# A change to a kernel

A Trainium2 kernel in raw Bass. Each change is traced through the code before it is run; then its result is given, and at the end why.

## The inputs

From the reference program:

~~~python
kernel_name = 'mk_prb_d2_jaxref_r8_9daaf6'
~~~

The reference program's inputs, by name, type and shape:

~~~text
L0_attn_encodings: float32 [8, 512, 128]
L0_attn_attn_w: float32 [384, 128]
L0_attn_attn_b: float32 [384]
L0_attn_out_w: float32 [128, 128]
L0_attn_out_b: float32 [128]
L0_ffn_w_fc: float32 [512, 128]
L0_ffn_b_fc: float32 [512]
L0_ffn_w_proj: float32 [128, 512]
L0_ffn_b_proj: float32 [128]
L1_attn_Wq: float32 [128, 128]
L1_attn_Wkv: float32 [256, 128]
L1_attn_Wo: float32 [128, 128]
L1_ffn_Wg: float32 [8, 128, 512]
L1_ffn_Wu: float32 [8, 128, 512]
L1_ffn_Wd: float32 [8, 512, 128]
~~~

## The kernel

This version passes the check below. Parts that the changes do not touch are left out, as marked.

~~~python
from contextlib import ExitStack
import numpy as np
import concourse.bass as bass
from concourse import mybir
F32 = mybir.dt.float32
F32R = mybir.dt.float32r
BF16 = mybir.dt.bfloat16
U32 = mybir.dt.uint32
ALU = mybir.AluOpType
ACT = mybir.ActivationFunctionType
AX = mybir.AxisListType
B, N, D = 8, 512, 128
HEADS, HD = 16, 8
EXPERTS = 8
P = 128
NT = N // P
STEPS = EXPERTS * B
FFN = 512
NC = FFN // P
QBLK = 32
PARTS = 3
PLANES, HALVES = 2, 2
HEADS_A_QUAD = PLANES * HALVES
# ... lines 24 to 30 stand in the diff
IMAGE_SLOTS = (((0, 2), (0, 1)), ((1,), (2,)))
RH, LAG = 4, 3
NEG = -1.0e30
# ... lines 34 to 36 left out
TINY = 2.0 ** -126
# ... lines 38 to 51 stand in the diff
    def __init__(self, eng, sem):
        self.eng, self.sem, self.n = eng, sem, 0
    def inc(self, ins):
        self.n += 1
        return ins.then_inc(self.sem, 1)
# ... lines 57 to 94 stand in the diff
    for c in range(HEADS_A_QUAD):
        j, r = c // HALVES, c % HALVES
        v = ((g // QUADS_A_BATCH * NT + kb) * HEADS + HEADS_A_QUAD * (g % QUADS_A_BATCH) + c) * (HD + 1)
        at = EXP_AT[n] + EXP_WIDTH[n] * r + col
        ins = nc.tensor.matmul(pv_bank[VW * c:VW * c + HD + 1, N - w:N], V[:, v:v + HD + 1],
                               E[:, (PLANES * g + j) % slots, at:at + w], start=kb == 0, stop=kb == NT - 1)
    return ins
def maxima(nc, bank, mask, mx, g, n, r, j):
    for kb, col in UNITS[n]:
        w = width(kb)
        part = bank[:, col:col + w]
        ins = nc.vector.tensor_tensor_reduce(part, part, mask[:, N - w:N], 1.0, NEG, ALU.add, ALU.max,
# ... lines 107 to 113 stand in the diff
    return nc.vector.scalar_tensor_tensor(neg_part(nm, 1), mx[:, g % 2, :, :], -1.0, neg_part(nm, 0).bitcast(F32), ALU.mult, ALU.subtract)
def keep_causal(nc, E, n):
    blocks = E[:, EXP_AT[n]:EXP_AT[n] + HALVES * EXP_WIDTH[n]].rearrange("p (r c) -> p r c", r=HALVES)
    part, pattern = blocks[:, :, 0:P * len(UNITS[n])], [[0, HALVES], [0, len(UNITS[n])], [1, P]]
# ... lines 118 to 124 stand in the diff
    with ExitStack() as keep:
        def sb(name, shape, dt=F32):
            return keep.enter_context(nc.sbuf_tensor(name, shape, dt))
        ident, identb, identr, mask = sb("ident", [P, P]), sb("identb", [P, P], BF16), sb("identr", [P, P], F32R), sb("mask", [P, N], BF16)
        pairs = [keep.enter_context(nc.psum_tensor(f"bank_pair{i}", [P, 2, N], F32)) for i in range(3)]
        banks = [pairs[i // 2][:, i % 2, :] if i < 6 else keep.enter_context(nc.psum_tensor(f"bank{i}", [P, N], F32)) for i in range(8)]
# ... lines 131 to 137 stand in the diff
        attend_moe(nc, xT, acc, (wg, wu, wd), pairs, banks, (identr, mask, V, nm), stacks, st_d, o_d[1])
        finish(nc, xs, acc, ident, sel, banks, wo1, o_d[1], out)
def order_of_projections():
    first, second = [(QUADS_A_BATCH * b - 5, 0, b) for b in range(B)], [(QUADS_A_BATCH * b + 9, 1, b) for b in range(B)]
    return {(layer, b): m for m, (_, layer, b) in enumerate(sorted(first + second))}
def units_in_order():
    order = []
    for g in range(FIRST, QUADS + 7):
        b, u = g // QUADS_A_BATCH, g % QUADS_A_BATCH
        def put(unit, wanted):
            if wanted:
# ... lines 149 to 155 stand in the diff
        put(("Q", 0, b + 2), u == 3 and 0 <= b + 2 < B)
        scores_and_keys(1)
        put(("X", 1, b - 2), u == 1 and 0 <= b - 2 < B)
# ... lines 159 to 172 stand in the diff
    with ExitStack() as ctx:
        def sb(name, shape, dt=F32):
            return ctx.enter_context(nc.sbuf_tensor("l0_" + name, shape, dt))
        def sem(name):
            return ctx.enter_context(nc.semaphore("l0_" + name))
        ident, identr, mask, V, nm, sel = consts
# ... lines 179 to 182 left out
        E, O, ms = sb("E", [P, SLOTS_E, COLS]), sb("O", [P, 2, N]), sb("ms", [MAXIMA, 2, N])
        mx = sb("mx", [P, 2, NT, HEADS_A_QUAD])
# ... lines 185 to 188 left out
        stats, mv = [sb(f"stats{i}", [P, NT, 6]) for i in range(2)], [sb(f"mv{i}", [P, NT, 2]) for i in range(2)]
        veps, rstd = [sb(f"veps{i}", [P, NT]) for i in range(2)], [sb(f"rstd{i}", [P, NT]) for i in range(2)]
# ... lines 191 to 197 stand in the diff
        TILE, XB = 0, 1
        amax, magic = sb("amax", [P, 2, 16]), sb("magic", [P, 2, 16])
        shifted, quant = sb("shifted", [P, 2, 512]), sb("quant", [P, 2, 512], BF16)
        xqT, gelu, hqT = sb("xqT", [P, N], BF16), sb("gelu", [P, NT, FFN]), sb("hqT", [P, NC, P], BF16)
# ... lines 202 to 207 left out
        ident_set, set_up, pool_step, rows_set, rows_in = (sem(n) for n in ("ident_set", "set_up", "pool_step", "rows_set", "rows_in"))
        bias_split, bias_out, bias_in, bqs_ready = (sem(n) for n in ("bias_split", "bias_out", "bias_in", "bqs_ready"))
# ... lines 210 to 212 left out
        xmagic_ready, xshifted_ready, xquant_ready, xq_turned, xqT_ready = (
            sem(n) for n in ("xmagic_ready", "xshifted_ready", "xquant_ready", "xq_turned", "xqT_ready"))
        qk_ready, qk32_ready, hi_ready, lo_ready = (sem(n) for n in ("qk_ready", "qk32_ready", "hi_ready", "lo_ready"))
        parts_out = sem("parts_out0"), sem("parts_out1")
        vals_ready, V_set = [sem(f"vals_ready{i}") for i in range(2)], [sem(f"V_set{i}") for i in range(2)]
        h_ready, gelu_ready = sem("h_ready"), sem("gelu_ready")
        magic_ready, shifted_ready, quant_ready, q_turned, qT_ready, y_ready, y_added = (
            sem(n) for n in ("magic_ready", "shifted_ready", "quant_ready", "q_turned", "qT_ready", "y_ready", "y_added"))
        at_in, den_in, rden_ready, rden_out, share_in, atT_ready, ao_ready, x1_ready, xhi_ready, xlo_ready = (
            sem(n) for n in ("at_in", "den_in", "rden_ready", "rden_out", "share_in", "atT_ready", "ao_ready", "x1_ready", "xhi_ready", "xlo_ready"))
        stack_in, o_out = [sem(f"stack_in{i}") for i in range(STACKS)], [sem(f"o_out{i}") for i in range(2)]
        mrow_in, pv_set, neg_ready, nm_ready, mT_ready, mrow_ready = (
            sem(n) for n in ("mrow_in", "pv_set", "neg_ready", "nm_ready", "mT_ready", "mrow_ready"))
        S_ready, S_used, T_ready, exp_done = sem("S_ready"), sem("S_used"), sem("T_ready"), sem("exp_done")
        masked, pv_done, O_copied = sem("masked"), sem("pv_done"), sem("O_copied")
        pv_bank, C_bank = banks[6], banks[7]
# ... lines 229 to 241 stand in the diff
            return 0 <= b < B
# ... lines 243 to 245 left out
        def in_range(g):
            return 0 <= g < QUADS
        def tile_of(g):
            return g - 1 if 0 <= g - 1 < NT * B else None
        block = ctx.enter_context(nc.Block())
        @block.sync
        def _(sp):
# ... lines 253 to 260 left out
                     (out_bias[0:1, :], bpj_in), (out_bias[1:2, :], bo_in), (wo[:, :], wo_in)]
# ... lines 262 to 272 stand in the diff
                sp.wait_ge(bias_out, 16)
# ... lines 274 to 285 stand in the diff
                    sp.wait_ge(rden_out, 16 * (y + 1))
                    sp.dma_start(share[:, :], rden_d[y].unsqueeze(1).to_broadcast([HEADS, HD, N])).then_inc(share_in, 16)
# ... lines 288 to 296 stand in the diff
                    store_parts(1, b - 2, 0)
                if in_range(g + 3):
                    if g > 0:
                        sp.wait_ge(T_ready, UNITS_A_QUAD * g)
                    if (g + 3) % QUADS_A_BATCH == 0:
# ... lines 302 to 308 stand in the diff
                        sp.wait_ge(done, 16 * (QUADS_A_BATCH // 2) * (y + 1))
# ... lines 310 to 327 left out
        def _(pool):
# ... lines 329 to 348 left out
            def shift_tile(q):
                pool.wait_ge(magic_ready, WQ + q + 1)
                shift(gelu[:, q % NT, :].rearrange("p (g k) -> p g k", k=QBLK), TILE, shifted_ready)
            def lo(layer, b, i):
                m = turn_of[layer, b]
                pool.wait_ge(hi_ready, 2 * m + i + 1)
                nc.gpsimd.tensor_tensor(q_k_lo[:, m % 2, i, :], qk32[:, i, :], q_k_hi[:, m % 2, i, :].bitcast(F32), ALU.subtract).then_inc(lo_ready, 1)
# ... lines 356 to 365 left out
            def causal(g, n):
                pool.wait_ge(exp_done, UNITS_A_QUAD * g + n + 1)
# ... lines 368 to 380 stand in the diff
                nc.gpsimd.memset(V[:, :].rearrange("p (h d) -> p h d", d=HD + 1)[:, :, HD:HD + 1], 1.0).then_inc(set_up, 1)
                nc.gpsimd.memset(nm[:, :, :].bitcast(F32), 0.0).then_inc(set_up, 1)
            def sel_setup():
                nc.gpsimd.memset(sel[:, :, :], 0.0).then_inc(set_up, 1)
                for block in range(4):
                    pool.wait_ge(set_up, 5 + block)
                    nc.gpsimd.affine_select(out=sel[:, :, :], in_=sel[:, :, :], compare_op=ALU.not_equal, fill=1.0, base=-2 * HEADS * block,
                                            pattern=[[-HEADS, 2], [-1, HEADS], [0, HD]], channel_multiplier=1).then_inc(set_up, 1)
# ... lines 389 to 406 stand in the diff
                    x_lo(y2)
# ... lines 408 to 414 stand in the diff
                if u == 1 and ok(a):
# ... lines 416 to 426 left out
        def _(dve):
# ... lines 428 to 434 left out
            def unshift(buf, done):
                nc.vector.tensor_tensor(
                    quant[:, buf, :].rearrange("p (g k) -> p g k", k=QBLK),
                    shifted[:, buf, :].rearrange("p (g k) -> p g k", k=QBLK),
                    magic[:, buf, :].unsqueeze(2).to_broadcast([P, 16, QBLK]), ALU.subtract).then_inc(done, 1)
            def magic_weight(src, m):
                if m > 0:
# ... lines 442 to 448 stand in the diff
                dve.wait_ge(shifted_ready, m + 1)
# ... lines 450 to 502 left out
            def add_attention(y):
                x_b = xs[:, bass.ts(y, N)]
                dve.wait_ge(ao_ready, y + 1)
                dve.wait_ge(y_added, NT * (y + 1))
                nc.vector.tensor_tensor(x_b, bank_of("A", 1, y), x_b, ALU.add).then_inc(x1_ready, 1)
            def maxima_of(g, n):
# ... lines 509 to 523 stand in the diff
                    dve.wait_ge(mT_ready, g)
# ... lines 525 to 546 left out
            for g, b, u in steps():
                a, y1, y2, q = b + 2, b - 1, b - 2, tile_of(g)
# ... lines 549 to 560 stand in the diff
                    normalize(0, a)
# ... lines 562 to 569 left out
                if q is not None:
# ... lines 571 to 580 stand in the diff
                    statistics(0, a)
# ... lines 582 to 595 left out
        def _(act):
            def exp(g, n):
                at_col, w, pair = EXP_AT[n % 3], EXP_WIDTH[n % 3], PLANES * g + n // 3
                act.wait_ge(T_ready, UNITS_A_QUAD * g + n + 1)
                if n % 3 == 0 and pair >= SLOTS_E:
                    act.wait_ge(pv_done, (pair - SLOTS_E) // PLANES + 1)
                nc.scalar.activation(E[:, pair % SLOTS_E, at_col:at_col + HALVES * w].rearrange("p (r c) -> p r c", r=HALVES),
                                     pair_of("T", g, n)[:, :, 0:w], ACT.Exp).then_inc(exp_done, 1)
            def outputs(g):
                act.wait_ge(pv_done, g + 1)
                if g > 1:
                    act.wait_ge(o_out[g % 2], 16 * (g // 2))
                nc.scalar.activation(O[:, g % 2, :], pv_bank[:, :], ACT.Copy).then_inc(O_copied, 1)
# ... lines 609 to 613 left out
            def copy_xT(layer, b):
# ... lines 615 to 620 left out
                if layer == 1:
                    nc.scalar.activation(xT[0][:, bass.ts(b, N)], bank_of("X", layer, b), ACT.Copy).then_inc(xhi_ready, 1)
# ... lines 623 to 629 stand in the diff
                bank = bank_of("QK"[i], layer, b)
# ... lines 631 to 641 left out
                nc.scalar.activation(q_k_hi[:, m % 2, i, :], bank, func, **args).then_inc(hi_ready, 1)
            def values(y):
# ... lines 644 to 653 stand in the diff
            def copy_tile(q):
# ... lines 655 to 662 left out
                act.dma_start(to, source).then_inc(w_in, 16)
# ... lines 664 to 704 stand in the diff
        @block.tensor
        def _(pe):
            def begin(*unit):
# ... lines 708 to 714 stand in the diff
                        if g + 1 == 0:
# ... lines 716 to 743 stand in the diff
                pe.wait_ge(nm_ready, g + 1)
                for t in range(NT):
                    ins = nc.tensor.matmul(bank[0:MAXIMA, bass.ts(t, P)], nm[:, t, :], identr[:, :], start=True, stop=True)
                ins.then_inc(mT_ready, 1)
            def PV(g, kb):
                if kb == 0:
# ... lines 750 to 755 stand in the diff
                        pe.wait_ge(pv_set, 1)
# ... lines 757 to 759 left out
            def turn_input(layer, b):
                pe.wait_ge(xn_ready[layer], b + 1)
                begin("X", layer, b)
                bank = bank_of("X", layer, b)
                for t in range(NT):
                    ins = nc.tensor.transpose(bank[:, bass.ts(t, P)], xn[layer][:, t, :], ident[:, :])
                ins.then_inc(tr_ready[layer], 1)
            def queries(layer, b):
                if layer == 0 and b == 0:
                    pe.wait_ge(w0_in, 16 * FIRST_LOADS)
                pe.wait_ge(xnT_ready[layer], b + 1)
                begin("Q", layer, b)
                nc.tensor.matmul(bank_of("Q", layer, b), wq[layer][:, :], xnT[layer][:, :], start=True, stop=True).then_inc(qk_ready, 1)
# ... lines 773 to 799 left out
# ... lines 800 to 819 stand in the diff
# ... lines 820 to 823 left out
            def project_attention(y):
                pe.wait_ge(atT_ready, y + 1)
                begin("A", 1, y)
                bank = bank_of("A", 1, y)
                for t in range(NT):
                    ins = nc.tensor.matmul(bank[:, bass.ts(t, D)], atT[:, bass.ts(t, P)], wo[:, :], start=True, stop=True)
                ins.then_inc(ao_ready, 1)
            pe.wait_ge(ident_set, 4)
            for g, b, u in steps():
                a, y1, y2, q = b + 2, b - 1, b - 2, tile_of(g)
# ... lines 834 to 874 stand in the diff
def attend_moe(nc, xT, acc, experts, pairs, banks, consts, stacks, st_d, o_d):
    wg_in, wu_in, wd_in = experts
    with ExitStack() as ctx:
        def sb(name, shape, dt=F32):
            return ctx.enter_context(nc.sbuf_tensor("a1_" + name, shape, dt))
        def sem(name):
            return ctx.enter_context(nc.semaphore("a1_" + name))
        identr, mask, V, nm = consts
        E = sb("E", [P, SLOTS_E, COLS])
        mx = sb("mx", [P, 2, NT, HEADS_A_QUAD])
        O, ms, warm = sb("O", [P, 2, N]), sb("ms", [MAXIMA, 2, N]), sb("warm", [P, 1])
# ... lines 886 to 889 left out
        stack_in, o_out = [sem(f"stack_in{i}") for i in range(STACKS)], [sem(f"o_out{i}") for i in range(2)]
        mrow_in = sem("mrow_in")
        pv_set, neg_ready, nm_ready, mT_ready, mrow_ready = (
            sem(n) for n in ("pv_set", "neg_ready", "nm_ready", "mT_ready", "mrow_ready"))
        S_ready, S_used, T_ready, exp_done = sem("S_ready"), sem("S_used"), sem("T_ready"), sem("exp_done")
        masked, pv_done, O_copied = sem("masked"), sem("pv_done"), sem("O_copied")
        acc_set, w_in, w_hi_ready, w_lo_ready = sem("acc_set"), sem("w_in"), sem("w_hi_ready"), sem("w_lo_ready")
        g_ready, u_ready, tanh_ready, silu_ready, h_ready = (
            sem(n) for n in ("g_ready", "u_ready", "tanh_ready", "silu_ready", "h_ready"))
        h_hi_ready, h_lo_ready, acc_ready, acc_added = (sem(n) for n in ("h_hi_ready", "h_lo_ready", "acc_ready", "acc_added"))
        def in_range(g):
            return 0 <= g < QUADS
        T_banks, S_banks, pv_bank, g_bank, u_bank, d_bank = pairs[0], banks[2:4], banks[4], banks[5], banks[6], banks[7]
        M_bank = S_banks[0]
        block = ctx.enter_context(nc.Block())
# ... lines 905 to 936 left out
            def lo(q):
                pool.wait_ge(h_hi_ready, q + 1)
                nc.gpsimd.tensor_tensor(h_lo[:, q % RH, :], h[:, q % RH, :], h_hi[:, q % RH, :].bitcast(F32),
                                        ALU.subtract).then_inc(h_lo_ready, 1)
# ... lines 941 to 944 left out
            def causal(g, n):
                pool.wait_ge(exp_done, UNITS_A_QUAD * g + n + 1)
                keep_causal(nc, E[:, (PLANES * g + n // 3) % SLOTS_E, :], n % 3).then_inc(masked, 1)
# ... lines 948 to 960 left out
        def _(act):
# ... lines 962 to 978 left out
            def exp(g, n):
                at, w, pair = EXP_AT[n % 3], EXP_WIDTH[n % 3], PLANES * g + n // 3
                act.wait_ge(T_ready, UNITS_A_QUAD * g + n + 1)
                if n % 3 == 0 and pair >= SLOTS_E:
                    act.wait_ge(pv_done, (pair - SLOTS_E) // PLANES + 1)
                nc.scalar.activation(E[:, pair % SLOTS_E, at:at + HALVES * w].rearrange("p (r c) -> p r c", r=HALVES),
                                     T_banks[:, :, 0:w], ACT.Exp).then_inc(exp_done, 1)
            def outputs(g):
                act.wait_ge(pv_done, g + 1)
                if g > 1:
                    act.wait_ge(o_out[g % 2], 16 * (g // 2))
                nc.scalar.activation(O[:, g % 2, :], pv_bank[:, :], ACT.Copy).then_inc(O_copied, 1)
# ... lines 991 to 1011 left out
            outputs(QUADS - 1)
# ... lines 1013 to 1023 stand in the diff
# ... lines 1024 to 1058 left out
                        negations(g + 1)
# ... lines 1060 to 1068 stand in the diff
                if here:
                    if m == 0:
# ... lines 1071 to 1089 stand in the diff
                pe.wait_ge(nm_ready, g + 1)
                for t in range(NT):
                    ins = nc.tensor.matmul(M_bank[0:MAXIMA, bass.ts(t, P)], nm[:, t, :], identr[:, :], start=True, stop=True)
                ins.then_inc(mT_ready, 1)
            def PV(g, kb):
                if kb == 0:
                    pe.wait_ge(masked, UNITS_A_QUAD * (g + 1))
                    if g > 0:
                        pe.wait_ge(O_copied, g)
                ins = values_by_probs(nc, pv_bank, V, E, g, kb, SLOTS_E)
                if kb == NT - 1:
                    ins.then_inc(pv_done, 1)
# ... lines 1102 to 1152 left out
        def sb(name, shape, dt=F32):
            return ctx.enter_context(nc.sbuf_tensor("f_" + name, shape, dt))
# ... lines 1155 to 1162 left out
        block = ctx.enter_context(nc.Block())
# ... lines 1164 to 1215 left out
def kernel(L0_attn_encodings, L0_attn_attn_w, L0_attn_attn_b, L0_attn_out_w, L0_attn_out_b, L0_ffn_w_fc, L0_ffn_b_fc,
# ... lines 1217 to 1223 stand in the diff
    arrays = {
# ... lines 1225 to 1240 left out
~~~

## The check

Each version is built for the chip and then run in the instruction-level simulator with its race detector on. The run must end, and the outputs must be finite and agree with the reference within bounds. A version can fail by a data race, a semaphore race, a deadlock, NaN or inf, wrong values, a read of memory that it has not written, or a refusal by the build. The simulator fills memory that was never written with NaN and refuses most reads of bytes that still belong to an earlier tile.

## Change 1, to the kernel above

~~~diff
--- before.py
+++ after.py
@@ -24,7 +24,7 @@
 QUADS_A_BATCH = HEADS // HEADS_A_QUAD
 QUADS = QUADS_A_BATCH * B
 SLOTS = 3
-SLOT_ROWS, MROWS = SLOTS * HD, 4
+SLOT_ROWS, MROWS = SLOTS * HD, 2
 ROWS = SLOT_ROWS + MROWS
 HALF, GROUP = P // 2, P // 4
 MAXIMA = HEADS_A_QUAD * 2
@@ -38,14 +38,15 @@
 VW = 32
 UNITS = [[(0, 0)], [(1, 128), (3, 0)], [(2, 0)]]
 UNITS_A_QUAD = PLANES * len(UNITS)
+SCORE_ORDER = (3, 4, 5, 0, 1, 2)
 SCORES = HALVES * UNITS_A_QUAD
 EXP_WIDTH = (512, 512, 256)
 EXP_AT = (0, 1024, 2048)
 COLS = 2560
 SLOTS_E = 3
-STACKS, STACKS_A_BUFFER = 4, 2
+STACKS = 4
 FIRST, WQ, FIRST_LOADS, SMALL_LOADS, PART_STORES = -7, 2, 4, 14, 16 * 6
-STACK_LOADS, MAX_LOADS = 16 * HALVES, 16 * HALVES
+STACK_LOADS, MAX_LOADS = 16 * HEADS_A_QUAD, 16 * MROWS
 def width(kb):
     return N - P * kb
 class Steps:
@@ -57,38 +58,36 @@
     def ready(self):
         self.eng.wait_ge(self.sem, self.n)
         self.eng.nop(nofuse=True)
-def row_of(g, r):
-    return HALF * r + GROUP * (g % STACKS_A_BUFFER)
-def buffer_of(stacks, g):
-    return stacks[g // STACKS_A_BUFFER % len(stacks)]
+def row_of(r, j):
+    return HALF * r + GROUP * j
 def load_stacks(sp, stacks, st_d, g, done):
-    image, st = st_d[g // QUADS_A_BATCH, g % QUADS_A_BATCH], buffer_of(stacks, g)
-    for r in range(HALVES):
-        row = row_of(g, r)
-        sp.dma_start(st[row:row + SLOT_ROWS, :, :, :].bitcast(F32), image[SLOT_ROWS * r:SLOT_ROWS * (r + 1)]).then_inc(done, 16)
+    image, st = st_d[g // QUADS_A_BATCH, g % QUADS_A_BATCH], stacks[g % STACKS]
+    for head in range(HEADS_A_QUAD):
+        row = GROUP * head
+        sp.dma_start(st[row:row + SLOT_ROWS, :, :].bitcast(F32), image[head]).then_inc(done, 16)
 def load_maxima(sp, stacks, ms, g, done):
-    st = buffer_of(stacks, g)
-    for r in range(HALVES):
-        row = row_of(g, r) + SLOT_ROWS
-        rows = ms[MROWS * r:MROWS * (r + 1), g % 2, :].unsqueeze(1).to_broadcast([MROWS, PLANES, N])
-        sp.dma_start(st[row:row + MROWS, :, 0, :].bitcast(F32), rows).then_inc(done, 16)
+    st = stacks[g % STACKS]
+    for part in range(MROWS):
+        rows = ms[HEADS_A_QUAD * part:HEADS_A_QUAD * (part + 1), g % 2, :]
+        sp.dma_start(st[SLOT_ROWS + part:P:GROUP, 0, :].bitcast(F32), rows).then_inc(done, 16)
 def store_outputs(sp, o_d, O, g, done):
     b, u = g // QUADS_A_BATCH, g % QUADS_A_BATCH
     sp.dma_start(o_d[b, HEADS_A_QUAD * u:HEADS_A_QUAD * (u + 1)].rearrange("c k n -> (c k) n"), O[:, g % 2, :]).then_inc(done, 16)
 def spread(nc, bank, sel, rden, b):
     rows = slice(2 * HEADS * (b // 2), 2 * HEADS * (b // 2 + 1))
     return nc.tensor.matmul(bank[:, :], sel[rows, b % 2, :], rden[rows, :], start=True, stop=True)
-def scores(nc, bank, stacks, g, r, block, first, last):
-    j, t, col = block
-    w, st, rows = P * (t + 1), buffer_of(stacks, g), slice(row_of(g, r), row_of(g, r) + SLOT_ROWS)
-    return nc.tensor.matmul(bank[:, col:col + w], st[rows, j, 0, bass.ts(t, P)], st[rows, j, 1, 0:w], start=first, stop=last)
-def keys_by_queries(nc, bank, stacks, g, r, j, block):
+def scores(nc, bank, st, r, j, block, first, last):
     kb, col = block
-    w, st, rows = width(kb), buffer_of(stacks, g), slice(row_of(g, r), row_of(g, r) + ROWS)
-    return nc.tensor.matmul(bank[:, col:col + w], st[rows, j, 1, bass.ts(kb, P)], st[rows, j, 0, N - w:N], start=True, stop=True)
-def keep_warm(nc, pair, identb, mask):
-    for r in range(HALVES):
-        nc.tensor.matmul(pair[:, r, :], identb[:, :], mask[:, :], start=True, stop=True)
+    t, w, rows = NT - 1 - kb, width(kb), slice(row_of(r, j), row_of(r, j) + SLOT_ROWS)
+    return nc.tensor.matmul(bank[:, col:col + w], st[rows, 0, bass.ts(t, P)], st[rows, 1, 0:w], start=first, stop=last)
+def keys_by_queries(nc, bank, st, r, j, block):
+    kb, col = block
+    w, rows = width(kb), slice(row_of(r, j), row_of(r, j) + ROWS)
+    return nc.tensor.matmul(bank[:, col:col + w], st[rows, 1, bass.ts(kb, P)], st[rows, 0, N - w:N], start=True, stop=True)
+def keep_warm(nc, bank, identr):
+    columns = identr[:, :].unsqueeze(1).to_broadcast([P, NT, P])
+    for _ in range(2):
+        nc.tensor.matmul(bank[:, :], identr[:, :], columns, start=True, stop=True)
 def values_by_probs(nc, pv_bank, V, E, g, kb, slots):
     n, col = next((n, col) for n, unit in enumerate(UNITS) for block, col in unit if block == kb)
     w = width(kb)
@@ -107,7 +106,7 @@
                                              mx[:, g % 2, NT - 1 - kb, PLANES * r + j:PLANES * r + j + 1])
     return ins
 def neg_part(nm, part):
-    return nm[:, :, :].rearrange("p t (h c) -> p t h c", h=HEADS_A_QUAD)[:, :, :, part]
+    return nm[:, :, HEADS_A_QUAD * part:HEADS_A_QUAD * (part + 1)]
 def negate(nc, nm, mx, g):
     return nc.vector.tensor_scalar(neg_part(nm, 0), mx[:, g % 2, :, :], -1.0, None, ALU.mult)
 def negate_rest(nc, nm, mx, g):
@@ -118,7 +117,7 @@
     return nc.gpsimd.affine_select(out=part, in_=part, compare_op=ALU.is_ge, fill=0.0, base=0, pattern=pattern, channel_multiplier=-1)
 def build(nc, x, wq0, wk0, wv0, bq0, bk0, bv0, wo0, bo0, w_fc, b_fc, w_proj, b_proj,
           wq1, wk1, wv1, wo1, wg, wu, wd, out):
-    st_d = nc.dram_tensor("stack_d", [B, QUADS_A_BATCH, HALVES * SLOT_ROWS, PLANES, 2, N], F32, kind="Internal").ap()
+    st_d = nc.dram_tensor("stack_d", [B, QUADS_A_BATCH, HEADS_A_QUAD, SLOT_ROWS, 2, N], F32, kind="Internal").ap()
     o_d = [nc.dram_tensor(f"o{layer}_d", [B, HEADS, VW, N], F32, kind="Internal").ap() for layer in range(2)]
     rden_d = nc.dram_tensor("rden_d", [B, HEADS, N], F32, kind="Internal").ap()
     fb_d = nc.dram_tensor("fc_bias_parts_d", [PARTS, FFN], BF16, kind="Internal").ap()
@@ -131,7 +130,7 @@
         V, nm = sb("V", [P, B * NT * HEADS * (HD + 1)]), sb("nm", [P, NT, MAXIMA], F32R)
         xs, sel = sb("xs", [P, B * N]), sb("sel", [P, 2, P])
         xT = sb("xT_hi", [P, B * N], F32R), sb("xT_lo", [P, B * N], F32R)
-        stacks = [sb(f"st{i}", [P, PLANES, 2, N], F32R) for i in range(STACKS // STACKS_A_BUFFER)]
+        stacks = [sb(f"st{i}", [P, 2, N], F32R) for i in range(STACKS)]
         layer0(nc, pairs, banks, (ident, identr, mask, V, nm, sel), identb, xs, xT, stacks, st_d, o_d[0], rden_d, fb_d,
                ((wq0, wk0, wv0, bq0, bk0, bv0), (wq1, wk1, wv1)), wo0, (x, w_fc, b_fc, w_proj, b_proj, bo0))
         acc = sb("acc", [P, B * N])
@@ -149,7 +148,7 @@
                 order.append(unit)
         def scores_and_keys(n):
             put(("S", g + 1, n), 0 <= g + 1 < QUADS)
-            put(("T", g, n), 0 <= g < QUADS)
+            put(("T", g - 1, n + 3) if n < 3 else ("T", g, n - 3), 0 <= (g - 1 if n < 3 else g) < QUADS)
         scores_and_keys(0)
         put(("V", 0, b + 1), u == 0 and 0 <= b + 1 < B)
         put(("K", 1, b - 2), u == 2 and 0 <= b - 2 < B)
@@ -159,14 +158,12 @@
         put(("V", 1, b - 2), u == 2 and 0 <= b - 2 < B)
         put(("K", 0, b + 2), u == 3 and 0 <= b + 2 < B)
         scores_and_keys(2)
+        put(("X", 0, b + 2), u == 2 and 0 <= b + 2 < B)
         scores_and_keys(3)
+        put(("A", 1, b - 1), u == 3 and 0 <= b - 1 < B)
         scores_and_keys(4)
         scores_and_keys(5)
-        put(("F", b, 0), u == 0 and 0 <= b < B)
-        put(("F", b, 1), u == 0 and 0 <= b < B)
         put(("Q", 1, b - 2), u == 1 and 0 <= b - 2 < B)
-        put(("X", 0, b + 2), u == 2 and 0 <= b + 2 < B)
-        put(("A", 1, b - 1), u == 3 and 0 <= b - 1 < B)
         put(("M", g + 1, 0), 0 <= g + 1 < QUADS)
     return order
 def layer0(nc, pairs, banks, consts, identb, xs, xT, stacks, st_d, o_d, rden_d, fb_d, weights, wo_in, ffn):
@@ -191,7 +188,7 @@
         xn, xnT = [sb(f"xn{i}", [P, NT, D]) for i in range(2)], [sb(f"xnT{i}", [P, N]) for i in range(2)]
         qk32 = sb("qk32", [P, 2, N])
         q_k_hi, q_k_lo = sb("q_k_hi", [P, 2, 2, N], F32R), sb("q_k_lo", [P, 2, 2, N], F32R)
-        st_rows = sb("st_rows", [MROWS, PLANES, N])
+        st_rows = sb("st_rows", [HEADS_A_QUAD, N])
         wfc, wpj = sb("wfc", [P, FFN], BF16), sb("wpj", [P, NC, D], BF16)
         bfc = sb("bfc", [PARTS, FFN], BF16)
         out_bias, ones, onesb = sb("out_bias", [2, D]), sb("ones", [2, P]), sb("onesb", [PARTS, P], BF16)
@@ -229,13 +226,14 @@
         order = units_in_order()
         place = {unit: i for i, unit in enumerate(order)}
         QT = C_bank[:, 0:N // 2].bitcast(BF16)
+        def h_bank(t):
+            return (pv_bank, C_bank)[t % 2]
         def pair_of(*unit):
             return pairs[place[unit] % 3]
         def bank_of(*unit):
             return pairs[place[unit] % 3][:, 0, :]
         def read_out(kind, i, n):
             return {"S": (S_used, UNITS_A_QUAD * i + n + 1), "T": (exp_done, UNITS_A_QUAD * i + n + 1), "M": (mrow_ready, i + 1),
-                    "F": (gelu_ready, 2 * i + n + 1),
                     "Q": (hi_ready, 2 * turn_of.get((i, n), 0) + 1), "K": (hi_ready, 2 * turn_of.get((i, n), 0) + 2),
                     "V": (V_set[i % 2], n + 1), "X": ((xnT_ready[0], xhi_ready)[i % 2], n + 1), "A": (x1_ready, n + 1)}[kind]
         def ok(b):
@@ -262,11 +260,10 @@
             for to, source in small:
                 sp.dma_start(to, source).then_inc(w_in, 16)
             load_x(1, B, x_rest_in)
-            sp.wait_ge(rows_set, 3)
-            for g in range(STACKS):
-                for r in range(HALVES):
-                    row = row_of(g, r) + SLOT_ROWS
-                    sp.dma_start(buffer_of(stacks, g)[row:row + MROWS, :, 1, :].bitcast(F32), st_rows[:, :, :]).then_inc(rows_in, 16)
+            sp.wait_ge(rows_set, 1)
+            for st in stacks:
+                for part in range(MROWS):
+                    sp.dma_start(st[SLOT_ROWS + part:P:GROUP, 1, :].bitcast(F32), st_rows[:, :]).then_inc(rows_in, 16)
             def bring_bias():
                 sp.wait_ge(bias_split, 1)
                 sp.dma_start(fb_d.rearrange("(o a) n -> o a n", o=1), bfc_parts[:, :, :]).then_inc(bias_out, 16)
@@ -274,12 +271,11 @@
                 sp.dma_start(bfc[:, :], fb_d).then_inc(bias_in, 16)
             def store_parts(layer, b, i):
                 m = turn_of[layer, b]
-                halves = st_d[b].rearrange("u (r s) j i n -> (u r) (s j) i n", r=HALVES)
+                heads = st_d[b].rearrange("u h s i n -> (u h) s i n")
                 for part, (parts, ready) in enumerate(((q_k_hi, hi_ready), (q_k_lo, lo_ready))):
                     sp.wait_ge(ready, 2 * m + i + 1)
                     for slot in IMAGE_SLOTS[part][i]:
-                        row = slot * HD * PLANES
-                        sp.dma_start(halves[:, row:row + HD * PLANES, i, :], parts[:, m % 2, i, :].bitcast(F32)).then_inc(parts_out[m % 2], 16)
+                        sp.dma_start(heads[:, HD * slot:HD * (slot + 1), i, :], parts[:, m % 2, i, :].bitcast(F32)).then_inc(parts_out[m % 2], 16)
             for g, b, u in steps():
                 y = b - 1
                 if u == 3 and ok(y):
@@ -288,9 +284,9 @@
                 if in_range(g):
                     sp.wait_ge(mrow_ready, g + 1)
                     load_maxima(sp, stacks, ms, g, mrow_in)
-                if in_range(g - 1):
-                    sp.wait_ge(O_copied, g)
-                    store_outputs(sp, o_d, O, g - 1, o_out[(g - 1) % 2])
+                if in_range(g - 2):
+                    sp.wait_ge(O_copied, g - 1)
+                    store_outputs(sp, o_d, O, g - 2, o_out[g % 2])
                 if u == 0 and ok(b + 1):
                     store_parts(0, b + 1, 1)
                 if u == 2 and ok(b - 2):
@@ -302,7 +298,7 @@
                         m = turn_of[0, (g + 3) // QUADS_A_BATCH]
                         sp.wait_ge(parts_out[m % 2], PART_STORES * (m // 2 + 1))
                     if g + 3 < STACKS:
-                        sp.wait_ge(rows_in, 16 * HALVES * STACKS)
+                        sp.wait_ge(rows_in, 16 * MROWS * STACKS)
                     load_stacks(sp, stacks, st_d, g + 3, stack_in[(g + 3) % STACKS])
                 if u == 1 and ok(y):
                     for done in o_out:
@@ -368,13 +364,7 @@
                 keep_causal(nc, E[:, (PLANES * g + n // 3) % SLOTS_E, :], n % 3).then_inc(masked, 1)
             def rest_of_setup():
                 nc.gpsimd.memset(mask[:, :], 0.0).then_inc(set_up, 1)
-                nc.gpsimd.memset(st_rows[:, :, :], 1.0).then_inc(rows_set, 1)
-                pool.wait_ge(rows_set, 1)
-                for plane in range(PLANES):
-                    part = st_rows[:, plane, :]
-                    pool.wait_ge(rows_set, plane + 1)
-                    nc.gpsimd.affine_select(out=part, in_=part, compare_op=ALU.is_ge, fill=0.0, base=1 if plane == 0 else -2,
-                                            pattern=[[0, N]], channel_multiplier=-1 if plane == 0 else 1).then_inc(rows_set, 1)
+                nc.gpsimd.memset(st_rows[:, :], 1.0).then_inc(rows_set, 1)
                 pool.wait_ge(set_up, 1)
                 nc.gpsimd.affine_select(out=mask[:, N - P:N], in_=mask[:, N - P:N], compare_op=ALU.is_ge, fill=NEG,
                                         base=0, pattern=[[-1, P]], channel_multiplier=1).then_inc(set_up, 1)
@@ -389,18 +379,20 @@
                 pool.wait_ge(set_up, 9)
             for g, b, u in steps():
                 a, y1, y2, q = b + 2, b - 1, b - 2, tile_of(g)
+                if in_range(g - 1):
+                    causal(g - 1, 3)
                 if u == 2 and ok(y2):
                     lo(1, y2, 0)
+                if u == 3 and ok(a):
+                    lo(0, a, 0)
+                if in_range(g - 1):
+                    causal(g - 1, 4)
+                if q is not None:
+                    shift_tile(q)
+                if in_range(g - 1):
+                    causal(g - 1, 5)
                 if u == 3 and ok(y1):
                     divide(y1)
-                if q is not None:
-                    shift_tile(q)
-                if in_range(g):
-                    causal(g, 0)
-                if u == 3 and ok(a):
-                    lo(0, a, 0)
-                if in_range(g):
-                    causal(g, 1)
                 if u == 2 and ok(y2):
                     lo(1, y2, 1)
                 if u == 1 and ok(y2):
@@ -408,7 +400,7 @@
                 if u == 3 and ok(a):
                     lo(0, a, 1)
                 if in_range(g):
-                    for n in range(2, UNITS_A_QUAD):
+                    for n in range(3):
                         causal(g, n)
                 if u == 0 and ok(y2):
                     rstd_of(1, y2)
@@ -442,7 +434,7 @@
                     dve.wait_ge(quant_ready, m)
                 magic_of(src, TILE, magic_ready)
             def magic_tile(q):
-                dve.wait_ge(gelu_ready, 2 * (q // NT) + q % NT // 2 + 1)
+                dve.wait_ge(gelu_ready, q + 1)
                 dve.wait_ge(quant_ready, WQ + q)
                 magic_of(gelu[:, q % NT, :].rearrange("p (g k) -> p g k", k=QBLK), TILE, magic_ready)
             def unshift_tile(m):
@@ -509,15 +501,12 @@
                 dve.wait_ge(S_ready, UNITS_A_QUAD * g + n + 1)
                 if n == 0 and g > 1:
                     dve.wait_ge(nm_ready, g - 1)
-                if n < 4:
-                    t, j = NT - 1 - n % 2, n // 2
+                pair, j = pair_of("S", g, n), n // 3
+                for kb, col in UNITS[n % 3]:
+                    t = NT - 1 - kb
                     out = mx[:, g % 2, t, :].rearrange("p (r j) -> p r j", j=PLANES)[:, :, j]
-                    src = pair_of("S", g, n)[:, :, 0:P * (t + 1)]
-                else:
-                    t = 5 - n
-                    out = mx[:, g % 2, t, :]
-                    src = pair_of("S", g, n)[:, :, :].rearrange("p r (j c) -> p (r j) c", j=PLANES)[:, :, 0:P * (t + 1)]
-                nc.vector.tensor_reduce(out, src, AX.X, ALU.max).then_inc(S_used, 1)
+                    ins = nc.vector.tensor_reduce(out, pair[:, :, col:col + width(kb)], AX.X, ALU.max)
+                ins.then_inc(S_used, 1)
             def negations(g):
                 dve.wait_ge(S_used, UNITS_A_QUAD * (g + 1))
                 if g > 0:
@@ -549,12 +538,12 @@
                 S = in_range(g + 1)
                 if S:
                     maxima_of(g + 1, 0)
-                if q is not None:
-                    magic_tile(q)
                 if u == 0 and ok(b + 1):
                     values(b + 1)
                 if S:
                     maxima_of(g + 1, 1)
+                if q is not None:
+                    magic_tile(q)
                 if u == 1 and ok(y2):
                     normalize(1, y2)
                 if u == 2 and ok(a):
@@ -571,10 +560,11 @@
                     unshift_tile(WQ + q)
                 if S:
                     maxima_of(g + 1, 4)
+                if u == 3 and ok(y1):
+                    add_attention(y1)
+                if S:
                     maxima_of(g + 1, 5)
                     negations(g + 1)
-                if u == 3 and ok(y1):
-                    add_attention(y1)
                 if u == 0 and ok(y2):
                     statistics(1, y2)
                 if u == 1 and ok(a):
@@ -623,7 +613,7 @@
             def copy_xq(a):
                 act.wait_ge(xq_turned, a + 1)
                 if a > 0:
-                    act.wait_ge(h_ready, 2 * a)
+                    act.wait_ge(h_ready, NT * a)
                 nc.scalar.activation(xqT[:, :], QT, ACT.Copy).then_inc(xqT_ready, 1)
             def parts(layer, b, i):
                 m = turn_of[layer, b]
@@ -644,10 +634,13 @@
                 act.wait_ge(vals_ready[1], y + 1)
                 heads = V[:, bass.ds(y * NT * HEADS * (HD + 1), NT * HEADS * (HD + 1))].rearrange("p (h d) -> p h d", d=HD + 1)
                 nc.scalar.activation(heads[:, :, 0:HD], bank_of("V", 1, y).rearrange("p (h d) -> p h d", d=HD), ACT.Copy).then_inc(V_set[1], 1)
-            def gelus(a, half):
-                act.wait_ge(h_ready, 2 * a + half + 1)
-                act.wait_ge(shifted_ready, WQ + (NT * (a - 1) + 2 * half + 2 if a > 0 else 0))
-                nc.scalar.activation(gelu[:, 2 * half:2 * half + 2, :], pair_of("F", a, half)[:, :, :], ACT.Gelu).then_inc(gelu_ready, 1)
+            def gelus(a, t):
+                act.wait_ge(h_ready, NT * a + t + 1)
+                if a > 0:
+                    act.wait_ge(shifted_ready, WQ + NT * (a - 1) + t + 1)
+                else:
+                    act.wait_ge(shifted_ready, WQ)
+                nc.scalar.activation(gelu[:, t, :], h_bank(t)[:, :], ACT.Gelu).then_inc(gelu_ready, 1)
             def copy_qT(dst, m):
                 act.wait_ge(q_turned, m + 1)
                 nc.scalar.activation(dst, QT, ACT.Copy).then_inc(qT_ready, 1)
@@ -664,41 +657,42 @@
             for g, b, u in steps():
                 a, y1, y2, q = b + 2, b - 1, b - 2, tile_of(g)
                 if in_range(g - 1):
-                    outputs(g - 1)
-                if in_range(g):
-                    exp(g, 0)
+                    exp(g - 1, 3)
                 if u == 2 and ok(y2):
                     parts(1, y2, 1)
                 if u == 3 and ok(a):
                     parts(0, a, 0)
-                if in_range(g):
-                    exp(g, 1)
+                if in_range(g - 1):
+                    exp(g - 1, 4)
                 if u == 1 and ok(y2):
                     copy_xT(1, y2)
                 if u == 2 and ok(y2):
                     values(y2)
                 if u == 3 and ok(a):
                     parts(0, a, 1)
+                if in_range(g - 1):
+                    exp(g - 1, 5)
+                if u == 2 and ok(a):
+                    copy_xT(0, a)
                 if in_range(g):
-                    exp(g, 2)
+                    exp(g, 0)
                 if u == 2 and ok(b + 1):
                     copy_xq(b + 1)
                 if in_range(g):
-                    exp(g, 3)
-                    exp(g, 4)
+                    exp(g, 1)
                 if q is not None:
                     copy_tile(q)
                 if in_range(g):
-                    exp(g, 5)
+                    exp(g, 2)
+                if in_range(g - 1):
+                    outputs(g - 1)
                 if u == 1 and ok(y2):
                     parts(1, y2, 0)
-                if u == 2 and ok(a):
-                    copy_xT(0, a)
                 if in_range(g + 1):
                     copy_mrow(g + 1)
                 if u == 0 and ok(b):
-                    gelus(b, 0)
-                    gelus(b, 1)
+                    for t in range(NT):
+                        gelus(b, t)
                 if g == FIRST + 3:
                     copy_qT(wfc[:, :], 0)
                     copy_qT(wpj[:, :, :].rearrange("p c n -> p (c n)"), 1)
@@ -708,7 +702,8 @@
                 if place[unit] >= 3:
                     pe.wait_ge(*read_out(*order[place[unit] - 3]))
             def scores_and_keys(g, n):
-                more, here = in_range(g + 1), in_range(g)
+                back, m = (g - 1, n + 3) if n < 3 else (g, n - 3)
+                more, here = in_range(g + 1), in_range(back)
                 if more:
                     if n == 0:
                         pe.wait_ge(stack_in[(g + 1) % STACKS], STACK_LOADS * ((g + 1) // STACKS + 1))
@@ -716,28 +711,35 @@
                             pe.wait_ge(set_up, 2)
                     begin("S", g + 1, n)
                 if here:
-                    if n == 0:
-                        pe.wait_ge(mrow_in, MAX_LOADS * (g + 1))
-                    begin("T", g, n)
-                t = NT - 1 - n % 2 if n < 4 else 5 - n
-                score_blocks = [(n // 2, t, 0)] if n < 4 else [(j, t, j * N // PLANES) for j in range(PLANES)]
-                key_blocks = UNITS[n % 3]
+                    if m == 0:
+                        pe.wait_ge(mrow_in, MAX_LOADS * (back + 1))
+                    begin("T", back, m)
+                score_blocks, key_blocks = UNITS[n % 3], UNITS[m % 3]
                 for k in range(2):
                     for r in range(HALVES):
                         if more and k < len(score_blocks):
-                            scores(nc, pair_of("S", g + 1, n)[:, r, :], stacks, g + 1, r, score_blocks[k], k == 0, False)
+                            scores(nc, pair_of("S", g + 1, n)[:, r, :], stacks[(g + 1) % STACKS], r, n // 3, score_blocks[k], k == 0, False)
                     for r in range(HALVES):
                         if here and k < len(key_blocks):
-                            ins = keys_by_queries(nc, pair_of("T", g, n)[:, r, :], stacks, g, r, n // 3, key_blocks[k])
+                            ins = keys_by_queries(nc, pair_of("T", back, m)[:, r, :], stacks[back % STACKS], r, m // 3, key_blocks[k])
                             if r == HALVES - 1 and k == len(key_blocks) - 1:
                                 ins.then_inc(T_ready, 1)
                 if more:
-                    blocks, w = len(score_blocks), P * (t + 1)
                     for r in range(HALVES):
-                        diagonal = pair_of("S", g + 1, n)[:, r, :].rearrange("p (j c) -> p j c", j=blocks)[:, :, w - P:w]
-                        part = mask[:, N - P:N].unsqueeze(1).to_broadcast([P, blocks, P])
+                        tiles = pair_of("S", g + 1, n)[:, r, :].rearrange("p (a c) -> p a c", c=P)
+                        diagonal = (tiles[:, 3:4, :], tiles[:, 0:4:3, :], tiles[:, 1:2, :])[n % 3]
+                        part = mask[:, N - P:N].unsqueeze(1).to_broadcast([P, len(score_blocks), P])
                         ins = nc.tensor.matmul(diagonal, identb[:, :], part, start=False, stop=True)
                     ins.then_inc(S_ready, 1)
+            def fill(g, n):
+                if in_range(g) and (g % QUADS_A_BATCH != 1 or n > 1):
+                    if g > 1:
+                        pe.wait_ge(O_copied, g - 1)
+                    else:
+                        pe.wait_ge(pv_set, 1)
+                    if g % QUADS_A_BATCH == 1:
+                        pe.wait_ge(gelu_ready, NT * (g // QUADS_A_BATCH) + 3)
+                    keep_warm(nc, pv_bank, identr)
             def maxima_rows(g):
                 begin("M", g, 0)
                 bank = bank_of("M", g, 0)
@@ -750,6 +752,7 @@
                     pe.wait_ge(masked, UNITS_A_QUAD * (g + 1))
                     if g % QUADS_A_BATCH == 0:
                         pe.wait_ge(V_set[0], g // QUADS_A_BATCH + 1)
+                        pe.wait_ge(gelu_ready, NT * (g // QUADS_A_BATCH) + 3)
                     if g > 0:
                         pe.wait_ge(O_copied, g)
                     else:
@@ -800,20 +803,26 @@
             def turn_tile(q, xq_copied):
                 pe.wait_ge(quant_ready, WQ + q + 1)
                 pe.wait_ge(xqT_ready, xq_copied)
+                if q % NT == 0:
+                    pe.wait_ge(gelu_ready, q + NT)
                 if q > 0:
                     pe.wait_ge(y_added, q)
                 turn_quant(TILE, q_turned)
-            def fc(a, half):
-                pe.wait_ge(xqT_ready, a + 1)
-                if a == 0:
-                    pe.wait_ge(bias_in, 16)
-                begin("F", a, half)
-                pair = pair_of("F", a, half)
-                for r in range(2):
-                    t = 2 * half + r
-                    nc.tensor.matmul(pair[:, r, :], xqT[:, bass.ts(t, P)], wfc[:, :], start=True, stop=False)
-                    ins = nc.tensor.matmul(pair[:, r, :], onesb[:, :], bfc[:, :], start=False, stop=True)
-                ins.then_inc(h_ready, 1)
+            def fc(a, t):
+                if t == 0:
+                    pe.wait_ge(xqT_ready, a + 1)
+                    if a == 0:
+                        pe.wait_ge(bias_in, 16)
+                        pe.wait_ge(pv_set, 1)
+                    else:
+                        pe.wait_ge(O_copied, QUADS_A_BATCH * a)
+                elif t == 1:
+                    if a > 0:
+                        pe.wait_ge(y_added, NT * a)
+                else:
+                    pe.wait_ge(gelu_ready, NT * a + t - 1)
+                nc.tensor.matmul(h_bank(t)[:, :], xqT[:, bass.ts(t, P)], wfc[:, :], start=True, stop=False)
+                nc.tensor.matmul(h_bank(t)[:, :], onesb[:, :], bfc[:, :], start=False, stop=True).then_inc(h_ready, 1)
             def proj(q):
                 pe.wait_ge(qT_ready, WQ + q + 1)
                 y = C_bank[:, 0:D]
@@ -834,41 +843,51 @@
                 scores_and_keys(g, 0)
                 if u == 0 and ok(b + 1):
                     values(0, b + 1)
+                if u == 1 and ok(b):
+                    fc(b, 2)
                 if u == 2 and ok(y2):
                     keys(1, y2)
                 if u == 3 and ok(a):
                     queries(0, a)
+                fill(g, 1)
                 scores_and_keys(g, 1)
+                if u == 1 and ok(b):
+                    fc(b, 3)
                 if u == 1 and ok(y2):
                     turn_input(1, y2)
                 if u == 2 and ok(y2):
                     values(1, y2)
                 if u == 3 and ok(a):
                     keys(0, a)
+                fill(g, 2)
                 scores_and_keys(g, 2)
+                if u == 2 and ok(a):
+                    turn_input(0, a)
+                fill(g, 3)
+                scores_and_keys(g, 3)
                 if u == 2 and ok(b + 1):
                     turn_x(b + 1)
-                scores_and_keys(g, 3)
+                if u == 3 and ok(y1):
+                    project_attention(y1)
                 scores_and_keys(g, 4)
+                if in_range(g - 1):
+                    PV(g - 1, 0)
+                    PV(g - 1, 1)
                 if q is not None:
                     turn_tile(q, min(b + 2 if u >= 2 else b + 1, B))
                 scores_and_keys(g, 5)
+                if in_range(g - 1):
+                    PV(g - 1, 2)
+                    PV(g - 1, 3)
                 if q is not None:
                     proj(q)
+                if u == 1 and ok(y2):
+                    queries(1, y2)
+                if in_range(g + 1):
+                    maxima_rows(g + 1)
                 if u == 0 and ok(b):
                     fc(b, 0)
                     fc(b, 1)
-                if u == 1 and ok(y2):
-                    queries(1, y2)
-                if u == 2 and ok(a):
-                    turn_input(0, a)
-                if u == 3 and ok(y1):
-                    project_attention(y1)
-                if in_range(g + 1):
-                    maxima_rows(g + 1)
-                if in_range(g):
-                    for kb in range(NT):
-                        PV(g, kb)
                 if g == FIRST + 3:
                     turn_weight(0)
                     turn_weight(1)
@@ -1013,11 +1032,12 @@
         @block.vector
         def _(dve):
             nc.vector.memset(pv_bank[:, :], 0.0).then_inc(pv_set, 1)
-            def unit(g, n):
-                if n == 0 and g > 1:
+            def unit(g, i):
+                n = SCORE_ORDER[i]
+                if i == 0 and g > 1:
                     dve.wait_ge(nm_ready, g - 1)
                 for r in range(HALVES):
-                    dve.wait_ge(S_ready, SCORES * g + 2 * n + r + 1)
+                    dve.wait_ge(S_ready, SCORES * g + 2 * i + r + 1)
                     maxima(nc, S_banks[r], mask, mx, g, n % 3, r, n // 3).then_inc(S_used, 1)
             def negations(g):
                 dve.wait_ge(S_used, SCORES * (g + 1))
@@ -1060,9 +1080,10 @@
             add_acc(STEPS - 1)
         @block.tensor
         def _(pe):
-            def scores_and_keys(g, n, m):
+            def scores_and_keys(g, i, m):
+                n = None if i is None else SCORE_ORDER[i]
                 more, here = n is not None and in_range(g + 1), m is not None and in_range(g)
-                if more and n == 0:
+                if more and i == 0:
                     pe.wait_ge(stack_in[(g + 1) % STACKS], STACK_LOADS * ((g + 1) // STACKS + 1))
                     if g + 1 > 0:
                         pe.wait_ge(mrow_ready, g + 1)
@@ -1071,19 +1092,19 @@
                         pe.wait_ge(mrow_in, MAX_LOADS * (g + 1))
                     if g > 0 or m > 0:
                         pe.wait_ge(exp_done, UNITS_A_QUAD * g + m)
-                score_blocks = [(n // 3, NT - 1 - kb, col) for kb, col in UNITS[n % 3]] if more else []
+                score_blocks = UNITS[n % 3] if more else []
                 key_blocks = UNITS[m % 3] if here else []
                 for k in range(2):
                     for r in range(HALVES):
                         if k < len(score_blocks):
-                            if k == 0 and n > 0:
-                                pe.wait_ge(S_used, SCORES * (g + 1) + 2 * n + r - 1)
-                            ins = scores(nc, S_banks[r], stacks, g + 1, r, score_blocks[k], True, True)
+                            if k == 0 and i > 0:
+                                pe.wait_ge(S_used, SCORES * (g + 1) + 2 * i + r - 1)
+                            ins = scores(nc, S_banks[r], stacks[(g + 1) % STACKS], r, n // 3, score_blocks[k], True, True)
                             if k == len(score_blocks) - 1:
                                 ins.then_inc(S_ready, 1)
                     for r in range(HALVES):
                         if k < len(key_blocks):
-                            ins = keys_by_queries(nc, T_banks[:, r, :], stacks, g, r, m // 3, key_blocks[k])
+                            ins = keys_by_queries(nc, T_banks[:, r, :], stacks[g % STACKS], r, m // 3, key_blocks[k])
                             if r == HALVES - 1 and k == len(key_blocks) - 1:
                                 ins.then_inc(T_ready, 1)
             def maxima_rows(g):
@@ -1217,7 +1238,7 @@
            L0_ffn_w_proj, L0_ffn_b_proj, L1_attn_Wq, L1_attn_Wkv, L1_attn_Wo, L1_ffn_Wg, L1_ffn_Wu, L1_ffn_Wd):
     import concourse.bacc as bacc
     from concourse.bass_utils import run_bass_kernel_spmd
-    rows = np.arange(D).reshape(QUADS_A_BATCH, PLANES, HALVES, HD).transpose(0, 2, 3, 1).reshape(-1)
+    rows = np.arange(D).reshape(QUADS_A_BATCH, PLANES, HALVES, HD).transpose(0, 2, 1, 3).reshape(-1)
     w = np.asarray(L0_attn_attn_w).reshape(HEADS, 3, HD, D).transpose(1, 0, 2, 3).reshape(3, D, D)
     bias = np.asarray(L0_attn_attn_b).reshape(HEADS, 3, HD).transpose(1, 0, 2).reshape(3, D)
     kv = np.asarray(L1_attn_Wkv).reshape(2, D, D)
~~~

### Trace

1. Hunks in order.
- Constants: `MROWS` 4→2, `SCORE_ORDER`, four stacks, `STACK_LOADS` 64, `MAX_LOADS` 32.
- Helpers: `row_of(r, j)`, loads, scores, keys, `keep_warm`.
- `neg_part`: contiguous columns of `nm`. `st_d` is [B,4,4,24,2,N]; stacks are [P,2,N].
- Unit order: T lags by three units, F is removed, X and A move. `st_rows` is [4,N]; `h_bank` is `pv_bank`/`C_bank`.
- SP: row loads, `heads` view, output stores one step later.
- Pool, DVE, ACT: new order; gelu per tile.
- PE: lagged T, `fill`, `fc` per tile, PV for g-1.
- Layer 1: score order. Host: row permutation.

2. Do the heads agree? The host order is (u,r,j,d), so `heads[:, 8*slot:8*slot+8, i, :]` receives head 2r+j. `image[head]` lands at row 32·head, which equals 64r+32j. `mx` column `PLANES * r + j` is the same number. `nm` column 4·part+2r+j becomes `ms` row 4·part+2r+j, and `st[24+part:128:32, 0]` names partitions 24, 56, 88, 120 for part 0. Actual head 2j+r matches `values_by_probs`. All agree.

3. Are the extra rows right? `st_rows` is all 1.0 and loads into plane 1, rows 24 and 25 of each group; maxima hi and rest load into plane 0. T contracts 26 rows, adding both parts times one. S contracts only 24. `rows_in` gets 4·2·16 = 128, and the wait is `16 * MROWS * STACKS` = 128. The DMA partition step is in dim 0, as the Trainium skill's DMA page requires. Each stack gets 4 loads = 64 and a maxima set gets 2 = 32, matching the constants.

4. Is a stack overwritten early? SP at step g waits `T_ready` 6g, which covers all T of g-1, then loads g+3 into slot (g-1)%4. The lagged T(g-1,5) is counted in 6g. For g = 10 the wait is 60. Closed.

5. Score blocks: n%3 = 1 gives kb 1 at columns 128..511 and kb 3 at 0..127. The first block has `start` true and clears the bank; the second overwrites clear bits. Diagonals lie in tile 3 (n%3=0), tiles 0 and 3 (`0:4:3`), and tile 1 (n%3=2). DVE reads `col:col+width(kb)` into t = 3-kb, and `S_used` rises once per unit. Correct.

6. Does PE issue order match `units_in_order`? u=3 gives S0,T3',Q,S1,T4',K,S2,T5',S3,T0,A,S4,T1,S5,T2,M on both sides. u=2 puts X after T5' on both; u=1 puts X1 after T4' and Q1 before M on both. The pair rotation stays aligned.

7. Can `begin` deadlock? At u=3, S5 waits for A, i.e. `x1_ready`; DVE now does `add_attention` after maxima 4 and before maxima 5. At u=2, S4 waits for X, and ACT copies it before exp(g,0). At u=1, S3 waits for X1, copied after exp(g-1,4). At u=0, S2 waits for V, which DVE handles before maxima 1. Each source precedes its waiter.

8. The moved `divide`: SP at u=3 waits `rden_out` before the maxima of g. `divide` follows causal(g-1,5), which needs T(g-1,5) in PE's third call. Of the maxima loads that call needs only `mrow_in` of g-1, besides earlier readouts. T(g,0) comes in the fourth. The atT producer's body stands in omitted lines; DVE's printed tail puts no atT work after maxima 4.

9. E slots: exp(g,0) uses pair 2g and waits `pv_done` (2g-3)//2+1 = g-1, supplied by PE step g-1. exp(g,3), run in step g+1, waits `pv_done` g, supplied in step g. Live pairs 2g-2, 2g-1, 2g fill three slots. `masked` 6g covers causal(g-1,5). First trip: PV(0) runs in step 1.

10. `pv_bank`: fc(b,0) waits `O_copied` 4b, so outputs(4b-1) has read it. fc(b,2) waits `gelu_ready` 4b+1. PV(4b,0) waits 4b+3, the third gelu. `fill` waits `O_copied` g-1, and at u=1 also 4b+3, with n=1 skipped before fc is drained. For b=0, `pv_set` stands in. PV starts every quadrant with `start` at full width, so warm-up values in rows 0..8 vanish; other rows stay finite.

11. `C_bank`: fc(b,1) waits `y_added` 4b; fc(b,3) waits `gelu_ready` 4b+2; turn_tile(4b) waits `gelu_ready` 4b+4. For b=0, `xqT_ready` 1 covers the last copy from QT. Could `y_added` 4b come too late? proj(4b-1) is issued just before fc(b,0), and its `qT_ready` comes from copy_tile, ahead of exp(g,2). The DVE add itself is in omitted lines and cannot be placed.

12. Does ACT block in `gelus`? gelus(b,3) at the end of step 4b needs fc(b,3), after PE's second call in step 4b+1. That call needs M(4b+1), copied before the gelus, and S(4b+2,0), read by DVE. T(4b,3) needs exp(4b,2), already done. No cycle. Gelu slot t is reused after `shifted_ready` WQ+4(b-1)+t+1, which follows both readers. copy_xq waits h_ready 4a, all four tiles.

13. Outputs: SP stores g-2 on `o_out[g % 2]`, the same parity. At g=4b+1 each parity has 2b stores, and the wait is 32(y+1) = 32b. outputs(g) waits 16(g//2). The last store, quad 31, is at g=33, inside the loop.

14. Is `keep_warm` legal? The stationary and moving operands are both float32r, 512 moving columns, one bank. The moving AP is [P,4,128] with a zero step and the output is [P,512]: equal counts, different ranks. The Trainium skill does not say whether a rank difference is refused; no printed line shows a refusal.

15. Layer 1: PE and DVE both index by i, with n from `SCORE_ORDER`. Bank r's wait is `SCORES*(g+1)+2i+r-1`; for i=1, r=0 that is the first read. `n // 3` selects the same j in both. Ones rows persist. Layer 1 stays consistent.

16. Forecast: no certain fault emerges. The riskiest new access is fc and fill writing `pv_bank` around PV, closed by `pe.wait_ge(gelu_ready, NT * (g // QUADS_A_BATCH) + 3)` and the `O_copied` waits. What remains is a possible hang through the unseen `y_added` placement, and the mixed-rank matmul. A pass is the expectation.

Verdict before the run: it passes the check (chance of passing: 79 in 100).

### Result

The version passed the check.

## Why change 1 passed

A near version deadlocked:

~~~text
DeadlockException: Deadlock detected!
simulate(): machine quiescent with 19 timeline(s) still parked — deadlock:
  core 0 I-1740: parked on SemWait { wait: SyncWait { sync_type: semaphore, id: 170, ant_name: Some("l0_S_ready"), wait_mode: sem_ge_imm, wait_value: Some(54), wait_reg: None }, receive_overhead_ns: 7 }
  core 0 I-215: parked on SemWait { wait: SyncWait { sync_type: semaphore, id: 169, ant_name: Some("l0_mrow_ready"), wait_mode: sem_ge_imm, wait_value: Some(9), wait_reg: None }, receive_overhead_ns: 0 }
[cut]
~~~

From that version to this one:

~~~diff
--- before.py
+++ after.py
@@ -561,8 +561,9 @@
                 if S:
                     maxima_of(g + 1, 4)
+                if u == 3 and ok(y1):
+                    add_attention(y1)
+                if S:
                     maxima_of(g + 1, 5)
                     negations(g + 1)
-                if u == 3 and ok(y1):
-                    add_attention(y1)
                 if u == 0 and ok(y2):
                     statistics(1, y2)
~~~

The tightest spot is the rotation over three PSUM pairs. At u == 3 the order runs A, S4, T1, S5. `begin` therefore holds S5 on `read_out(*order[place[unit] - 3])`, which is A's `x1_ready`. Only `add_attention` raises that semaphore, and in this version the DVE runs it after `maxima_of(g + 1, 4)` and before `maxima_of(g + 1, 5)`.

In the near version it stood after `maxima_of(g + 1, 5)` and `negations(g + 1)`. The printed wait for `l0_S_ready` at 54 is UNITS_A_QUAD * 8 + 5 + 1, so it is maxima 5 of quad 8. The loop is at g = 7, u = 3, b = 1, y1 = 0, the first trip where A exists. The cut message does not show the PE's wait. Likely the PE was parked on `x1_ready` >= 1 before S(8,5), while the DVE waited for S(8,5) before raising it. `l0_mrow_ready` at 9 is the SP waiting for the maxima of quad 8, which follow from there.

In the kernel before the change, A was put after S5, so the late `add_attention` did no harm. The rule comes from the code: whoever reads out a unit must run before that engine waits for the unit three places later.

The trace in hindsight. Step 7 decided it: "At u=3, S5 waits for A", with `add_attention` between maxima 4 and 5, is exactly the edge that the near version breaks. Step 11 left the place of the `y_added` producer open because it stands in omitted lines; the passing run shows that it does not hang. Step 14 left the mixed-rank matmul of `keep_warm` open; the build and the simulator accepted it. Whether the chip runs the kernel correctly is not run.

To carry over. When a unit moves within a rotation of PSUM pairs, find the unit three places after it and check that the engine reading the moved unit does so before waiting for that later one.
